# Windowed self-attention, cross-attention with feed-forward, and a second cross-attention layer

A Trainium2 kernel in raw Bass, and a series of changes to it. Each change is traced through the code, then its result is given.

The work is cut into 24 units, three stages of eight batches, and each step of `STEPS` runs a software pipeline over several neighbouring units from one order string. The tensor engine fills two PSUM rings, `aps` with two entries drained by the scalar engine and `dps` with three drained by the vector engine, and `ring_places` gives every item that passes through a ring its place from that same order. Queries and keys are split into three bfloat16 parts, the first by the scalar engine and the other two by GpSimd, stored to DRAM and loaded back as stacked operands, and the scalar engine writes exponentials to `probs`, which the tensor engine multiplies by `vp` into `pv`. GpSimd also applies the norms; for the last stage the scalar engine sums squares into `nsum` and `norm_inputs` turns them into scaled inputs. Counting semaphores such as `act_filled`, `act_emptied`, `squares_summed` and `means_made` order the engines.

## The inputs

The reference program's inputs, by name, type and shape:

~~~text
x: float32 [8, 256, 128]
ctx_1024: float32 [8, 512, 128]
mask_BxS2_bf1: bool [8, 512]
L0_xattn_swq: float32 [128, 128]
L0_xattn_sbq: float32 [128]
L0_xattn_swk: float32 [128, 128]
L0_xattn_sbk: float32 [128]
L0_xattn_swv: float32 [128, 128]
L0_xattn_sbv: float32 [128]
L0_xattn_swo: float32 [128, 128]
L0_xattn_sbo: float32 [128]
L0_xattn_cwq: float32 [128, 128]
L0_xattn_cbq: float32 [128]
L0_xattn_cwk: float32 [128, 128]
L0_xattn_cbk: float32 [128]
L0_xattn_cwv: float32 [128, 128]
L0_xattn_cbv: float32 [128]
L0_xattn_cwo: float32 [128, 128]
L0_xattn_cbo: float32 [128]
L0_xattn_w1: float32 [128, 512]
L0_xattn_b1: float32 [512]
L0_xattn_w2: float32 [512, 128]
L0_xattn_b2: float32 [128]
L0_xattn_g1: float32 [128]
L0_xattn_be1: float32 [128]
L0_xattn_g2: float32 [128]
L0_xattn_be2: float32 [128]
L0_xattn_g3: float32 [128]
L0_xattn_be3: float32 [128]
L1_xattn_Wq: float32 [128, 128]
L1_xattn_Wk: float32 [128, 128]
L1_xattn_Wv: float32 [128, 128]
L1_xattn_Wo: float32 [128, 128]
L1_xattn_g_q: float32 [128]
L1_xattn_g_c: float32 [128]
L1_xattn_g_out: float32 [128]
~~~

## The kernel

This version passes the check below. Parts that the changes do not touch are left out, as marked.

~~~python
from contextlib import ExitStack
import numpy as np
import concourse.bass as bass
from concourse import mybir
ALU = mybir.AluOpType
ACT = mybir.ActivationFunctionType
AX = mybir.AxisListType
F32 = mybir.dt.float32
BF16 = mybir.dt.bfloat16
U8 = mybir.dt.uint8
U32 = mybir.dt.uint32
B, LQ, LK, D, H, FF, WIN = 8, 256, 512, 128, 16, 512, 64
DH = D // H
P = 128
QT = LQ // P
CT_N = LK // P
BLK = WIN
NBLK = LQ // BLK
PAD = BLK
SCALE = float(DH) ** -0.5
NEG = -1.0e30
CAP = 1.0e20
TINY = 1.0e-30
LN_EPS, RMS_EPS = 1e-5, 1e-6
QUADS = H // 4
PAIRS = (3, 2, 1)
NG = sum(PAIRS)
HALF = P // 2
LOCAL = H // 2
ROW_X = DH * NG
ROW_0 = ROW_X + 3
ROW_M = HALF - 3
STACKS = 3
KEYS = (LQ, LK, LK)
TILES = (QUADS, H, H)
MAXT = (QT * QUADS, QT * H, QT * H)
UNITS = 3 * B
class Unit:
    def __init__(self, index):
        self.index = index
        self.stage, self.batch = divmod(index, B)
        self.parity, self.stack = index % 2, index % STACKS
def unit(index):
    return Unit(index) if 0 <= index < UNITS else None
ACT_SMALL = ("XC", "Q", "K", "V", "A", "T", "H")
DVE_SMALL = ("B", "M0", "M1", "D", "O", "F")
FIRST_STEP = "XC Q K"
SECOND_STEP = "XC Q B K X X V M0 X X"
SELF = "S XC B3 S raw Q M1 K X D P0 X A S P1 X M0 O S X V P2"
LAST_SELF = ("X S XC X B3 X S raw Q X M1 D X P0 X K X S A X X P1 X S X M0 X O X X V X P2 X")
CROSS_FFN = ("X S XC X S B3 X S raw Q X S K M1 X H P0a X S D X P0b F X S X S A P1a X S sq0 O X S P1b X S V sq1 X S "
             "M0 P2a X S T sq2 X S P2b X S S P3a S")
CROSS = ("X S XC X S B3 X S raw Q X S K M1 X S P0a X S D X S P0b X S A P1a X S O X S P1b X S V sq0 X S M0 P2a "
         "X S sq1 X S P2b X S T sq2 X S P3a")
LAST_STEP = "B3 raw D A O"
ALL = (0, 1, 2, 3)
SQUARES_OF = {"sq0": (0, 1), "sq1": (2, 3), "sq2": (4, 5)}
class Step:
    def __init__(self, i):
        self.i = i
        self.main, self.nxt, self.n, self.ahead = unit(i), unit(i + 1), unit(i + 2), unit(i + 3)
        self.far = unit(i + 4)
        self.before, self.old = unit(i - 1), unit(i - 2)
        self.ffn, self.ffn_old = (u if u is not None and u.stage == 1 else None for u in (unit(i - 2), unit(i - 3)))
        self.items = [item for item in self.all_items() if item[1] is not None]
    def order(self):
        if self.i < 0:
            return FIRST_STEP if self.i == -2 else SECOND_STEP
        if self.main is None:
            return LAST_STEP
        if self.main.stage == 0:
            return SELF if self.nxt.stage == 0 else LAST_SELF
        return CROSS_FFN if self.ffn_old is not None else CROSS
    def unit_of(self, name):
        if name in ("XC", "Q", "K"):
            return self.n
        if name in ("V", "M0"):
            return self.nxt
        if name == "M1":
            return self.main
        if name in ("D", "A", "O"):
            return self.before
        if name == "B":
            return unit(0)
        return self.ffn if name == "T" else self.ffn_old
    def all_items(self):
        tile = pair = 0
        for name in self.order().split():
            if name == "S":
                yield "scores", self.main, tile
                tile += 1
            elif name == "X":
                yield "maxima", self.nxt, pair
                pair += 1
            elif name == "raw":
                yield "raw", self.before, None
            elif name in SQUARES_OF:
                far = self.far
                yield "squares", far if far is not None and far.stage == 2 else None, SQUARES_OF[name]
            elif name == "B3":
                known = self.before is not None
                yield "values", self.before, (3, ALL if known and self.before.stage == 0 else (2, 3))
            elif name[0] == "P":
                yield "values", self.main, (int(name[1]), {"": ALL, "a": (0, 1), "b": (2, 3)}[name[2:]])
            else:
                yield "act" if name in ACT_SMALL else "dve", self.unit_of(name), name
STEPS = [Step(i) for i in range(-2, UNITS + 1)]
def ring_places():
    act, dve = {}, {}
    for s in STEPS:
        for kind, u, what in s.items:
            if kind == "scores":
                act["S", u.index, what] = len(act)
            elif kind == "maxima":
                dve["X", u.index, 2 * what] = len(dve)
                dve["X", u.index, 2 * what + 1] = len(dve)
            elif kind == "act":
                act[what, u.index] = len(act)
            elif kind == "dve":
                dve[what, u.index] = len(dve)
    return act, dve
ACT_AT, DVE_AT = ring_places()
ACT_RING, DVE_RING = 2, 3
def values_before(u, quad=0, chunk=0):
    done = sum(4 if i < B else 8 for i in range(u.index))
    return done + (quad if u.stage == 0 else 2 * quad + chunk // 2)
def values_after(u):
    return values_before(u) + (4 if u.stage == 0 else 8)
STACK_LOADS = 16 * 4
def mask_loads(u):
    return 32 * ((u.index - u.stack) // STACKS - (2 * B + (u.stack - 2 * B) % STACKS - u.stack) // STACKS + 1)
def two_layer_kernel(nc, a, out):
    with ExitStack() as ctx:
        def sb(name, shape, dt=F32):
            return ctx.enter_context(nc.sbuf_tensor(name, shape, dt))
        def sem(name):
            return ctx.enter_context(nc.semaphore(name))
        aps = ctx.enter_context(nc.psum_tensor("aps", [P, ACT_RING, 1024], F32))
        dps = ctx.enter_context(nc.psum_tensor("dps", [P, DVE_RING, 512], F32))
        pv = ctx.enter_context(nc.psum_tensor("pv", [P, 512], F32))
        kst = [sb(f"kst{i}", [P, LOCAL, LK], BF16) for i in range(STACKS)]
        qst = [sb(f"qst{i}", [P, LOCAL, LQ], BF16) for i in range(STACKS)]
        probs = sb("probs", [P, QUADS, 4 * 1024])
        vp = [sb(f"vp{i}", [P, 4, H, 32]) for i in range(2)]
        xs = sb("xs", [P, B, QT, D])
        xn = sb("xn", [P, QT, D])
        cin = [sb(f"cin{i}", [P, CT_N, D]) for i in range(2)]
        cn = sb("cn", [P, CT_N, D])
        xc = [sb(f"xc{i}", [P, PAD + LQ + LK]) for i in range(2)]
        qf, kf = sb("qf", [P, LQ]), sb("kf", [P, LK])
        qr, kr = sb("qr", [P, LQ]), sb("kr", [P, LK])
        qs, ks = sb("qs", [P, 3, LQ], BF16), sb("ks", [P, 3, LK], BF16)
        negmax = sb("negmax", [P, QT, H])
        mcap = [sb(f"mcap{i}", [P, QT, H // 2]) for i in range(2)]
        mrest = [sb(f"mrest{i}", [P, QT, H // 2]) for i in range(2)]
        msplit = [sb(f"msplit{i}", [P, QT, P], BF16) for i in range(2)]
        mT = [sb(f"mT{i}", [3 * H // 2, LQ], BF16) for i in range(2)]
        raw = sb("raw", [P, 512])
        den, rden = sb("den", [P, 4, 8]), sb("rden", [P, 4, 8])
        att = sb("att", [P, QT, D])
        attT = sb("attT", [P, LQ])
        xb = sb("xb", [P, QT, D])
        nsq, nsum, nms, nrs = sb("nsq", [P, D]), sb("nsum", [P, 6]), sb("nms", [P, 6]), sb("nrs", [P, 6])
        minushalf, spare = sb("minushalf", [P, 8]), sb("spare", [P, 8])
        x2, x2b = sb("x2", [P, QT, D]), [sb(f"x2b{i}", [P, QT, D]) for i in range(2)]
        x2T = sb("x2T", [P, LQ])
        hT = sb("hT", [P, FF // P, LQ])
        class Norm:
            def __init__(self, name):
                self.y, self.z, self.zg = (sb(name + end, [P, QT, D]) for end in ("_y", "_z", "_zg"))
                self.bst, self.bag = sb(name + "_bst", [P, QT, 6]), sb(name + "_bag", [P, QT, 2])
                self.sq, self.ysum = sb(name + "_sq", [P, D]), sb(name + "_ysum", [P, QT])
                self.ms, self.rs = sb(name + "_ms", [P, QT]), sb(name + "_rs", [P, QT])
                self.summed, self.stats = sem(name + "_summed"), sem(name + "_stats")
                self.root, self.normed, self.scaled = sem(name + "_root"), sem(name + "_normed"), sem(name + "_scaled")
        attn_norm, ffn_norm = Norm("attn"), Norm("ffn")
        ident = sb("ident", [P, P])
        identb = sb("identb", [P, P], BF16)
        band = sb("band", [P, P], BF16)
        pick = sb("pick", [P, 72])
        win = sb("win", [P, 9, P])
        w = {f"v{s}": win[:, 3 * s + 2, :] for s in range(2)}
        w["v2"] = sb("w2v", [P, P])[:, :]
        w.update({n + str(s): sb(f"w{s}{n}", [P, P])[:, :] for s in range(3) for n in "qk"})
# ... lines 185 to 198 left out
        qd = nc.dram_tensor("q_parts", [P, NG, LQ], BF16).ap()
        kd = nc.dram_tensor("k_parts", [P, NG, LK], BF16).ap()
        kmd = nc.dram_tensor("key_mask_rows", [B, LK], BF16).ap()
        qd_rows = qd.rearrange("(h d) g q -> (d g) h q", d=DH)
        kd_rows = kd.rearrange("(h d) g q -> (d g) h q", d=DH)
        x_first, first_loaded = sem("x_first"), sem("first_loaded")
        consts_loaded, x_loaded = sem("consts_loaded"), sem("x_loaded")
        stack_zeroed = [sem(f"stack_zeroed{i}") for i in range(STACKS)]
# ... lines 207 to 211 left out
        split_set = sem("split_set")
        qk_weights, v_weights, bias_cols, bias_made = (sem("qk_weights"), sem("v_weights"), sem("bias_cols"),
                                                       sem("bias_made"))
        ctx_loaded = [sem("ctx_loaded0"), sem("ctx_loaded1")]
# ... lines 216 to 228 left out
        SQUARES = QT + CT_N
        def alone(eng):
            eng.sem_inc(waits_passed, 1)
        def rows_in(g, first, last):
            return slice(HALF * g + first, HALF * g + last)
        def halves(t):
            return t.rearrange("p t (g l) -> p t g l", g=2)
        def by_halves(weights):
            return weights.rearrange("p (a b e) -> p b a e", b=2, e=2 * DH)
        def as_halves(weights):
            return weights.rearrange("p (b a e) -> p b a e", b=2, a=QUADS)
        def ctx_loads(u):
            return 16 * ((u.index - B) // 2 + 1)
        def in_cross(u):
            return u.index - B
        def in_last(u):
            return u.index - 2 * B
        def load_rows(eng, i):
# ... lines 247 to 261 left out
        def first_loads():
            yield win[:, :, :], a["w_in"]
            yield cols[:, :], a["columns"]
            for g in range(2):
                yield (qk_cols[rows_in(g, 0, HALF), :],
                       a["columns"][:, 0:4].rearrange("(a b e) n -> a b e n", b=2, e=2 * DH)[:, g, :, :])
        def const_loads():
            yield identb[:, :], a["c_identb"]
            yield band[:, :], a["c_mask_q"][:, 1, :]
            yield wo[:, :, :], a["w_out"]
            yield pick[:, :], a["c_pick"]
            yield rows[:, :, :], a["vectors"].rearrange("(o v) d -> o v d", o=1).to_broadcast([P, 10, D])
            yield w1[:, :], a["L0_xattn_w1"]
            yield w2[:, :, :], a["L0_xattn_w2"].rearrange("(f p) d -> p f d", p=P)
        FIRST = 16 * len(list(first_loads()))
        CONSTS = 16 * len(list(const_loads()))
        STACK_ROWS = 16 * 10
        @block.sync
        def _(sp):
            sp.dma_start(xs[:, 0:2, :, :], a["x"][0:2].rearrange("b (t p) d -> p b t d", p=P)).then_inc(x_first, 16)
            sp.dma_start(ident[:, :], a["c_ident"]).then_inc(x_first, 16)
            for dst, src in first_loads():
                sp.dma_start(dst, src).then_inc(first_loaded, 16)
            for dst, src in const_loads():
                sp.dma_start(dst, src).then_inc(consts_loaded, 16)
            sp.wait_ge(stack_zeroed[1], 2)
            load_rows(sp, 1)
            def load_context(u):
                if u.index >= B + 2:
                    if u.stage == 1 or u.index - 2 < 2 * B:
                        sp.wait_ge(act_filled, ACT_AT["XC", u.index - 2] + 1)
                    else:
                        sp.wait_ge(inputs_normed, in_last(u) - 1)
                sp.dma_start(cin[u.parity][:, :, :], a["ctx_1024"][u.batch].rearrange("(t p) d -> p t d", p=P)
                             ).then_inc(ctx_loaded[u.parity], 16)
            def store_q(n):
                if n.index > 0:
                    sp.wait_ge(stacks_loaded, STACK_LOADS * n.index)
                sp.wait_ge(q_steps, 3 * n.index + 3)
                at = 0
                for count in PAIRS:
                    sp.dma_start(qd[:, at:at + count, :], qs[:, 0:count, :]).then_inc(q_stored, 16)
                    at += count
            def store_k(n):
                nk = KEYS[n.stage]
                sp.wait_ge(k_steps, 3 * n.index + 3)
                at = 0
                for part, count in enumerate(PAIRS):
                    sp.dma_start(kd[:, at:at + count, 0:nk], ks[:, part:part + 1, 0:nk].to_broadcast([P, count, nk])
                                 ).then_inc(k_stored, 16)
                    at += count
            def load_mask(n):
                if n.index >= STACKS:
                    old = unit(n.index - STACKS)
                    sp.wait_ge(act_filled, ACT_AT["S", old.index, TILES[old.stage] - 1] + 1)
                for g in range(2):
                    extra = kst[n.stack][rows_in(g, ROW_X, ROW_0), :, :]
                    if n.stage == 1 and n.batch < STACKS:
                        sp.dma_start(extra, a["c_zeros"]).then_inc(zeros_loaded[n.stack], 16)
                    elif n.stage == 2:
                        src = kmd[n.batch].rearrange("(o p k) -> o p k", o=1, p=1)
                        sp.dma_start(extra[0:1, :, :], src.to_broadcast([1, LOCAL, LK])
                                     ).then_inc(mask_rows[n.stack], 16)
# ... lines 325 to 338 left out
            def store_out(u):
                sp.wait_ge(attn_norm.scaled, u.index + 1)
                sp.dma_start(out[u.batch].rearrange("(t p) d -> p t d", p=P), attn_norm.zg[:, :, :]
                             ).then_inc(out_stored, 16)
            def load_maxima(u, half):
                mine = slice(LOCAL // 2 * half, LOCAL // 2 * half + LOCAL // 2)
                sp.wait_ge(dve_emptied, DVE_AT[f"M{half}", u.index] + 1)
                for g in range(2):
                    sp.dma_start(qst[u.stack][rows_in(g, ROW_M, HALF), mine, :], mT[half][12 * g:12 * g + 12, :]
                                 ).then_inc(mrows_loaded[half], 16)
# ... lines 349 to 380 left out
        def _(pe):
            pe.wait_ge(x_first, 32)
            def act_entry(*key):
                at = ACT_AT[key]
                if at >= ACT_RING:
                    pe.wait_ge(act_emptied, at - ACT_RING + 1)
                return aps[:, at % ACT_RING, :]
            def dve_entry(*key):
                at = DVE_AT[key]
                if at >= DVE_RING:
                    pe.wait_ge(dve_emptied, at - DVE_RING + 1)
                return dps[:, at % DVE_RING, :]
            def one_hot(g):
                return identb[rows_in(g, 0, HALF), HALF * g:HALF * g + BLK]
# ... lines 395 to 460 left out
            def weighted_values(u, quad, chunks):
# ... lines 462 to 467 left out
                for c in chunks:
                    for j in range(4):
# ... lines 470 to 473 left out
                        dst = region * LQ + (c * BLK if u.stage == 0 else 0)
                        mm = nc.tensor.matmul(pv[32 * j:32 * j + 32, dst:dst + n], vp[u.parity][:, c, 4 * quad + j, :],
                                              probs[:, quad, src:src + n], start=(quad == 0 and c == 0),
                                              stop=(quad == QUADS - 1 and c == 3), skip_group_check=True)
                mm.then_inc(pv_done, 1)
            def act_small(name, u):
                dst = act_entry(name, u.index)
                s = u.stage
                x, ct = xc[u.parity][:, 0:PAD + LQ], xc[u.parity][:, PAD + LQ:]
                if name == "XC":
                    if s == 2:
                        pe.wait_ge(inputs_normed, in_last(u) + 1)
                    elif s == 1:
                        pe.wait_ge(x_ready, u.index - B + 1)
                        pe.wait_ge(ctx_loaded[u.parity], ctx_loads(u))
                    elif u.index == 2:
                        pe.wait_ge(x_loaded, 16)
                    for t in range(QT):
                        src = xn[:, t, :] if s == 2 else xs[:, u.batch, t, :]
                        mm = nc.tensor.transpose(dst[:, t * P:(t + 1) * P], src, ident[:, :])
                    if s > 0:
                        for t in range(CT_N):
                            src = cn[:, t, :] if s == 2 else cin[u.parity][:, t, :]
                            mm = nc.tensor.transpose(dst[:, LQ + t * P:LQ + (t + 1) * P], src, ident[:, :])
                elif name == "Q":
                    if u.index == 0:
                        pe.wait_ge(first_loaded, FIRST)
                        pe.wait_ge(qk_weights, 6)
                    pe.wait_ge(act_emptied, ACT_AT["XC", u.index] + 1)
                    mm = nc.tensor.matmul(dst[:, 0:LQ], w[f"q{s}"], x[:, PAD:], start=True, stop=True)
                elif name == "K":
                    pe.wait_ge(act_emptied, ACT_AT["XC", u.index] + 1)
                    mm = nc.tensor.matmul(dst[:, 0:KEYS[s]], w[f"k{s}"], x[:, PAD:] if s == 0 else ct,
                                          start=True, stop=True)
                elif name == "V":
                    if u.index == 0:
                        pe.wait_ge(pads_set, 2)
                        pe.wait_ge(v_weights, 1)
                    pe.wait_ge(act_emptied, ACT_AT["XC", u.index] + 1)
                    for c in range(4):
                        src = x[:, c * BLK:c * BLK + P] if s == 0 else ct[:, c * P:(c + 1) * P]
                        mm = nc.tensor.matmul(dst[:, c * P:(c + 1) * P], src, w[f"v{s}"], start=True, stop=True)
                elif name == "A":
                    pe.wait_ge(dve_emptied, DVE_AT["D", u.index] + 1)
                    for t in range(QT):
                        mm = nc.tensor.transpose(dst[:, t * P:(t + 1) * P], att[:, t, :], ident[:, :])
                elif name == "T":
                    pe.wait_ge(x2_steps, 2 * in_cross(u) + 1)
                    for t in range(QT):
                        mm = nc.tensor.transpose(dst[:, t * P:(t + 1) * P], x2[:, t, :], ident[:, :])
                elif name == "H":
                    pe.wait_ge(act_emptied, ACT_AT["T", u.index] + 1)
                    for f in range(FF // P):
                        mm = nc.tensor.matmul(dst[:, f * LQ:(f + 1) * LQ], w1[:, f * P:(f + 1) * P], x2T[:, :],
                                              start=True, stop=True)
                mm.then_inc(act_filled, 1)
            def dve_small(name, u):
# ... lines 531 to 538 left out
                elif name == "D":
                    pe.wait_ge(raw_copied, u.index + 1)
                    for t in range(QT):
                        for r in range(2):
                            at = (2 * t + r) * 72
                            mm = nc.tensor.matmul(dst[:, at:at + 72], raw[:, r * LQ + t * P:r * LQ + (t + 1) * P],
                                                  pick[:, :], start=True, stop=True)
                elif name == "O":
                    pe.wait_ge(act_emptied, ACT_AT["A", u.index] + 1)
                    for t in range(QT):
                        mm = nc.tensor.matmul(dst[:, t * D:(t + 1) * D], attT[:, t * P:(t + 1) * P], wo[:, s, :],
                                              start=True, stop=True)
                elif name in ("M0", "M1"):
                    half = int(name[1])
                    pe.wait_ge(m_steps[half], 5 * u.index + 5)
# ... lines 554 to 576 left out
        def _(act):
            act.wait_ge(power_set, 1)
            nc.scalar.copy(spare[:, :], minushalf[:, :])
            act.wait_ge(stack_zeroed[0], 2)
            load_rows(act, 0)
            act.wait_ge(first_loaded, FIRST)
            def entry(*key):
                act.wait_ge(act_filled, ACT_AT[key] + 1)
                return aps[:, ACT_AT[key] % ACT_RING, :]
            def exponentials(u, t):
                src = entry("S", u.index, t)
                quad, part = (t, 0) if u.stage == 0 else (t // 4, t % 4)
                if part % 2 == 0 and u.index > 0:
                    old = unit(u.index - 1)
                    act.wait_ge(pv_done, values_before(old, quad, 0 if old.stage == 0 else 2 if u.stage == 0 else part) + 1)
                nc.scalar.activation(probs[:, quad, part * 1024:(part + 1) * 1024], src, ACT.Exp, scale=SCALE
                                     ).then_inc(act_emptied, 1)
            def take(name, u):
                s = u.stage
                src = entry(name, u.index)
                if name == "XC":
                    n = LQ if s == 0 else LQ + LK
                    nc.scalar.copy(xc[u.parity][:, PAD:PAD + n], src[:, 0:n]).then_inc(act_emptied, 1)
                elif name in ("Q", "K"):
                    n = LQ if name == "Q" else KEYS[s]
                    dst, parts, steps, stored = (qf, qs, q_steps, q_stored) if name == "Q" else (kf, ks, k_steps, k_stored)
                    if u.index > 0:
                        act.wait_ge(steps, 3 * u.index)
                        act.wait_ge(stored, 48 * u.index)
                    for to in (dst[:, 0:n], parts[:, 0, 0:n]):
                        if s == 2:
# ... lines 608 to 612 left out
                elif name == "V":
                    if u.index < 2:
                        act.wait_ge(values_set, 2)
                    else:
                        act.wait_ge(pv_done, values_after(unit(u.index - 2)))
                    for gg in range(2):
                        first = 4 * gg
                        ins = nc.scalar.copy(
                            vp[u.parity][:, :, :, :].rearrange("p c (r h) e -> p (c r) h e", r=2)
                            [:, :, first:first + 4, 16 * gg:16 * gg + DH],
                            src[:, 0:512].rearrange("p (c r h d) -> p (c r) h d", c=4, r=2, d=DH)
                            [:, :, first:first + 4, :])
                    ins.then_inc(act_emptied, 1)
                elif name == "A":
                    if u.index > 0:
                        act.wait_ge(dve_filled, DVE_AT["O", u.index - 1] + 1)
                    nc.scalar.copy(attT[:, :], src[:, 0:LQ]).then_inc(act_emptied, 1)
                elif name == "T":
                    nc.scalar.copy(x2T[:, :], src[:, 0:LQ]).then_inc(act_emptied, 1)
                elif name == "H":
                    if u.batch > 0:
                        act.wait_ge(dve_filled, DVE_AT["F", u.index - 1] + 1)
                    for f in range(FF // P):
                        ins = nc.scalar.activation(hT[:, f, :], src[:, f * LQ:(f + 1) * LQ], ACT.Gelu,
                                                   bias=cols[:, 6 + f:7 + f])
                    ins.then_inc(act_emptied, 1)
            def copy_raw(u):
                act.wait_ge(pv_done, values_after(u))
                if u.index > 0:
                    act.wait_ge(dve_filled, DVE_AT["D", u.index - 1] + 1)
                nc.scalar.copy(raw[:, :], pv[:, :]).then_inc(raw_copied, 1)
            def square_inputs(u, which):
                if which[0] == 0:
                    act.wait_ge(x_ready, u.index - B + 1)
                    act.wait_ge(ctx_loaded[u.parity], ctx_loads(u))
                    if u.batch > 0:
                        act.wait_ge(means_made, 2 * in_last(u))
                for k in which:
                    src = xs[:, u.batch, k, :] if k < QT else cin[u.parity][:, k - QT, :]
                    if in_last(u) * SQUARES + k > 0:
                        act.wait_ge(squares_summed, in_last(u) * SQUARES + k)
                    nc.scalar.activation(nsq[:, :], src, ACT.Square, accum_out=nsum[:, k:k + 1]
                                         ).then_inc(squares_summed, 1)
            for s in STEPS:
                for kind, u, what in s.items:
                    if kind == "scores":
                        exponentials(u, what)
                    elif kind == "act":
                        take(what, u)
                    elif kind == "raw":
                        copy_raw(u)
                    elif kind == "squares":
                        square_inputs(u, what)
        @block.vector
        def _(dve):
            nc.vector.memset(minushalf[:, :], -0.5).then_inc(power_set, 1)
            nc.vector.memset(zero[:, :], 0.0).then_inc(zero_set, 1)
            nc.vector.memset(kst[2][:, :, :].bitcast(U32), 0).then_inc(stack_zeroed[2], 1)
            nc.vector.memset(qst[2][:, :, :].bitcast(U32), 0).then_inc(stack_zeroed[2], 1)
            dve.wait_ge(first_loaded, FIRST)
            for s in range(3):
                for i, n in enumerate("qk"):
                    dst, src = as_halves(w[n + str(s)]), by_halves(win[:, 3 * s + i, :])
                    if s == 2:
                        ins = nc.vector.tensor_scalar(dst, src, cols[:, 4 + i:5 + i], None, ALU.mult)
                    else:
                        ins = nc.vector.tensor_copy(dst, src)
                    ins.then_inc(qk_weights, 1)
            nc.vector.tensor_scalar(w["v2"], win[:, 8, :], cols[:, 5:6], None, ALU.mult).then_inc(v_weights, 1)
            for i in range(2):
                nc.vector.memset(xc[i][:, 0:PAD], 0.0).then_inc(pads_set, 1)
            dve.wait_ge(zero_set, 1)
            for s in range(2):
                nc.vector.tensor_scalar(bvb[:, s, :], zero[:, :], cols[:, 10 + s:11 + s], None, ALU.add
                                        ).then_inc(bias_cols, 1)
            for i in range(2):
# ... lines 689 to 696 left out
            def make_key_mask():
                dve.wait_ge(mask_loaded, 16)
                nc.vector.tensor_scalar(kmask[:, :], kmu[:, :], -NEG, NEG, ALU.mult, ALU.add).then_inc(mask_made, 1)
            def entry(*key):
                dve.wait_ge(dve_filled, DVE_AT[key] + 1)
                return dps[:, DVE_AT[key] % DVE_RING, :]
# ... lines 703 to 716 left out
            def take(name, u):
                s = u.stage
                src = entry(name, u.index)
                if name == "B":
                    dve.wait_ge(consts_loaded, CONSTS)
                    nc.vector.tensor_tensor(bo2[0][:, :], src[:, 0:D], bob[0], ALU.add).then_inc(bias_made, 1)
                    nc.vector.tensor_tensor(bo2[1][:, :], src[:, D:2 * D], bob[1], ALU.add).then_inc(dve_emptied, 1)
                elif name == "D":
                    both = src[:, 0:4 * 72].rearrange("p (g c) -> p g c", g=4)
# ... lines 726 to 731 left out
                    nc.vector.tensor_tensor(
                        att[:, :, :].rearrange("p t (r h d) -> p (t r) h d", r=2, d=DH),
                        both[:, :, 0:64].rearrange("p g (h d) -> p g h d", d=DH),
                        rden[:, :, :].rearrange("p g (h o) -> p g h o", o=1).to_broadcast([P, 4, 8, DH]),
                        ALU.mult).then_inc(dve_emptied, 1)
                elif name in ("M0", "M1"):
                    half = int(name[1])
# ... lines 739 to 769 left out
            for s in STEPS:
                if s.i == 1:
                    make_key_mask()
                for kind, u, what in s.items:
# ... lines 774 to 776 left out
                    elif kind == "dve":
                        take(what, u)
        @block.gpsimd
        def _(pool):
            for i in range(2):
                nc.gpsimd.memset(kst[i][:, :, :].bitcast(U32), 0).then_inc(stack_zeroed[i], 1)
                nc.gpsimd.memset(qst[i][:, :, :].bitcast(U32), 0).then_inc(stack_zeroed[i], 1)
            for i in range(2):
                nc.gpsimd.memset(msplit[i][:, :, :], 0.0).then_inc(split_set, 1)
            pool.wait_ge(split_set, 2)
            pool.wait_ge(power_set, 1)
            def rows_of(t):
                return t.rearrange("p (o d) -> p o d", o=1).to_broadcast([P, QT, D])
            def split_maxima(u, half):
                steps, cap, rest = m_steps[half], halves(mcap[half][:, :, :]), halves(mrest[half][:, :, :])
                last = MAXT[u.stage] // 2 * (half + 1) - 1
                pool.wait_ge(dve_emptied, DVE_AT["X", u.index, last] + 1)
                if u.index > 0:
                    pool.wait_ge(dve_filled, DVE_AT[f"M{half}", u.index - 1] + 1)
                alone(pool)
                src = halves(negmax[:, :, H // 2 * half:H // 2 * (half + 1)])
                parts = msplit[half][:, :, 0:3 * H // 2].rearrange("p t (g i l) -> p t g i l", g=2, i=3)
                part = [parts[:, :, :, i, :] for i in range(3)]
                nc.gpsimd.tensor_scalar(cap, src, CAP, None, ALU.min).then_inc(steps, 1)
                nc.gpsimd.tensor_scalar(part[0], src, CAP, None, ALU.min).then_inc(steps, 1)
                pool.wait_ge(steps, 5 * u.index + 2)
                nc.gpsimd.tensor_tensor(rest, cap, part[0], ALU.subtract).then_inc(steps, 1)
                nc.gpsimd.tensor_tensor(part[1], cap, part[0], ALU.subtract).then_inc(steps, 1)
                pool.wait_ge(steps, 5 * u.index + 4)
                nc.gpsimd.tensor_tensor(part[2], rest, part[1], ALU.subtract).then_inc(steps, 1)
            def norm_inputs(u):
                pool.wait_ge(squares_summed, SQUARES * (in_last(u) + 1))
                alone(pool)
                nc.gpsimd.tensor_scalar(nms[:, :], nsum[:, :], 1.0 / D, RMS_EPS, ALU.mult, ALU.add
                                        ).then_inc(means_made, 1)
                pool.wait_ge(means_made, 2 * in_last(u) + 1)
                nc.gpsimd.tensor_tensor(nrs[:, :], nms[:, :], minushalf[:, 0:SQUARES], ALU.pow
                                        ).then_inc(means_made, 1)
                pool.wait_ge(means_made, 2 * in_last(u) + 2)
                pool.wait_ge(act_filled, ACT_AT["XC", u.index - 1] + 1)
                alone(pool)
                r = nrs[:, :].rearrange("p (t o) -> p t o", o=1).to_broadcast([P, SQUARES, D])
                nc.gpsimd.tensor_tensor(xn[:, :, :], xs[:, u.batch, :, :], r[:, 0:QT, :], ALU.mult)
                nc.gpsimd.tensor_tensor(cn[:, :, :], cin[u.parity][:, :, :], r[:, QT:, :], ALU.mult
                                        ).then_inc(inputs_normed, 1)
            def split(u, src, rest, parts, n, name, steps):
                pool.wait_ge(act_emptied, ACT_AT[name, u.index] + 1)
                nc.gpsimd.tensor_tensor(rest[:, 0:n], src[:, 0:n], parts[:, 0, 0:n], ALU.subtract).then_inc(steps, 1)
                nc.gpsimd.tensor_tensor(parts[:, 1, 0:n], src[:, 0:n], parts[:, 0, 0:n], ALU.subtract
                                        ).then_inc(steps, 1)
                pool.wait_ge(steps, 3 * u.index + 2)
                nc.gpsimd.tensor_tensor(parts[:, 2, 0:n], rest[:, 0:n], parts[:, 1, 0:n], ALU.subtract
                                        ).then_inc(steps, 1)
            def residual(u):
                if u.index > 0:
# ... lines 832 to 839 left out
                if u.stage < 2:
                    ins = nc.gpsimd.tensor_tensor(xb[:, :, :], xs[:, u.batch, :, :], rows_of(bo2[u.stage][:, :]),
                                                  ALU.add)
                else:
                    ins = nc.gpsimd.tensor_copy(xb[:, :, :], xs[:, u.batch, :, :])
                ins.then_inc(xb_ready, 1)
            def root(chain, u, count):
                pool.wait_ge(chain.stats, QT * count + QT)
                alone(pool)
                if u.stage == 2:
                    nc.gpsimd.tensor_scalar(chain.ms[:, :], chain.ysum[:, :], 1.0 / D, RMS_EPS, ALU.mult, ALU.add
                                            ).then_inc(chain.root, 1)
                else:
                    src = chain.bag[:, :, 1:2].rearrange("p t o -> p (t o)")
                    nc.gpsimd.tensor_scalar(chain.ms[:, :], src, LN_EPS, None, ALU.add).then_inc(chain.root, 1)
                pool.wait_ge(chain.root, 2 * count + 1)
                nc.gpsimd.tensor_tensor(chain.rs[:, :], chain.ms[:, :], minushalf[:, 0:QT], ALU.pow
                                        ).then_inc(chain.root, 1)
                pool.wait_ge(chain.root, 2 * count + 2)
            def layer_norm(chain, u, count, g, dst, ready):
                root(chain, u, count)
                for t in range(QT):
                    nc.gpsimd.tensor_scalar(chain.z[:, t, :], chain.y[:, t, :], chain.bag[:, t, 0:1],
                                            chain.rs[:, t:t + 1], ALU.subtract, ALU.mult).then_inc(chain.normed, 1)
                pool.wait_ge(chain.normed, QT * count + QT)
                nc.gpsimd.tensor_tensor(chain.zg[:, :, :], chain.z[:, :, :], rows_of(gam[g]), ALU.mult
                                        ).then_inc(chain.scaled, 1)
                pool.wait_ge(chain.scaled, count + 1)
                nc.gpsimd.tensor_tensor(dst[:, :, :], chain.zg[:, :, :], rows_of(bet[g]), ALU.add
                                        ).then_inc(ready, 1)
            def finish_attention(u):
                chain = attn_norm
                if u.stage == 2:
                    if u.batch > 0:
                        pool.wait_ge(out_stored, 16 * u.batch)
                    root(chain, u, u.index)
                    for t in range(QT):
                        nc.gpsimd.tensor_scalar(chain.z[:, t, :], chain.y[:, t, :], chain.rs[:, t:t + 1], None,
                                                ALU.mult).then_inc(chain.normed, 1)
                    pool.wait_ge(chain.normed, QT * u.index + QT)
                    nc.gpsimd.tensor_tensor(chain.zg[:, :, :], chain.z[:, :, :], rows_of(gam[3]), ALU.mult
# ... lines 881 to 883 left out
                else:
# ... lines 885 to 889 left out
                    pool.wait_ge(x2_steps, 2 * in_cross(u) + 1)
                    nc.gpsimd.tensor_tensor(x2b[u.parity][:, :, :], x2[:, :, :], rows_of(b2b), ALU.add).then_inc(x2_steps, 1)
            for s in STEPS:
                if s.main is not None:
# ... lines 894 to 941 left out
def kernel(**inputs):
# ... lines 943 to 947 left out
    def take(*names):
        return [np.asarray(given.pop(n)) for n in names]
# ... lines 950 to 961 left out
    for name, value in given.items():
        value = np.ascontiguousarray(value)
        arrays[f"in_{name}_dram"] = value
        args[name] = nc.dram_tensor(f"in_{name}_dram", value.shape, _mybir.dt.from_np(value.dtype),
                                    kind="ExternalInput").ap()
    out = nc.dram_tensor("out_0_dram", (B, LQ, D), F32, kind="ExternalOutput").ap()
# ... lines 968 to 971 left out
~~~

## The check

Each version is built for the chip and then run in the instruction-level simulator with its race detector on. The run must end, and the outputs must be finite and agree with the reference within bounds. A version can fail by a data race (a PSUM bank conflict among them), a semaphore race, a deadlock, NaN or inf, wrong values, a read of memory that it has not written, or a refusal by the build. The simulator fills memory that was never written with NaN and refuses most reads of bytes that still belong to an earlier tile.

## Change 1, to the kernel above

~~~diff
--- before.py
+++ after.py
@@ -496,13 +496,14 @@
                             src = cn[:, t, :] if s == 2 else cin[u.parity][:, t, :]
                             mm = nc.tensor.transpose(dst[:, LQ + t * P:LQ + (t + 1) * P], src, ident[:, :])
                 elif name == "Q":
-                    if u.index == 0:
-                        pe.wait_ge(first_loaded, FIRST)
-                        pe.wait_ge(qk_weights, 6)
                     pe.wait_ge(act_emptied, ACT_AT["XC", u.index] + 1)
+                    if u.batch == 0:
+                        pe.wait_ge(qk_weights, 2 * s + 1)
                     mm = nc.tensor.matmul(dst[:, 0:LQ], w[f"q{s}"], x[:, PAD:], start=True, stop=True)
                 elif name == "K":
                     pe.wait_ge(act_emptied, ACT_AT["XC", u.index] + 1)
+                    if u.batch == 0:
+                        pe.wait_ge(qk_weights, 2 * s + 2)
                     mm = nc.tensor.matmul(dst[:, 0:KEYS[s]], w[f"k{s}"], x[:, PAD:] if s == 0 else ct,
                                           start=True, stop=True)
                 elif name == "V":
~~~

In `act_small`, the change removes the tensor engine's waits on `first_loaded` and on all six `qk_weights` increments, and makes `Q` and `K` of each stage's first batch wait on `qk_weights` for their own matrix. Two things are to be checked: whether each `qk_weights` threshold implies that the matrix then read is written, and whether `V`'s reads of `win` stay ordered after the `first_loaded` transfers.

The vector engine writes the six matrices in one double loop, `for s in range(3):` around `enumerate("qk")`, each ending in `ins.then_inc(qk_weights, 1)`. The order q0, k0, q1, k1, q2, k2 gives counts 1 to 6. `Q` waits for `2 * s + 1`, so 1, 3, 5; `K` waits for 2, 4, 6. The Trainium skill's "PSUM — Partial Sum Buffer" makes VectorE's queue strict FIFO and an attached increment fire on completion, so each count covers its matrix. Later batches stand behind batch 0's wait on the tensor engine. The writes need only memsets and `first_loaded` before them, so no wait circles back.

`w["v0"]` and `w["v1"]` are slices of `win`, filled by one of the four `first_loads` transfers; `FIRST` is 64. `V` of unit 0 keeps `pe.wait_ge(v_weights, 1)`. That increment sits on the `tensor_scalar` writing `w["v2"]`, issued after `dve.wait_ge(first_loaded, FIRST)`. Count 1 therefore means that all four transfers have landed, and every later `V` follows unit 0's.

Verdict: it passes the check.

Result: the version passed the check.

## Change 2, to the kernel above

This one passes the check and is taken as given; a later change starts from it.

~~~diff
--- before.py
+++ after.py
@@ -46,12 +46,16 @@
 DVE_SMALL = ("B", "M0", "M1", "D", "O", "F")
 FIRST_STEP = "XC Q K"
 SECOND_STEP = "XC Q B K X X V M0 X X"
-SELF = "S XC B3 S raw Q M1 K X D P0 X A S P1 X M0 O S X V P2"
-LAST_SELF = ("X S XC X B3 X S raw Q X M1 D X P0 X K X S A X X P1 X S X M0 X O X X V X P2 X")
-CROSS_FFN = ("X S XC X S B3 X S raw Q X S K M1 X H P0a X S D X P0b F X S X S A P1a X S sq0 O X S P1b X S V sq1 X S "
-             "M0 P2a X S T sq2 X S P2b X S S P3a S")
-CROSS = ("X S XC X S B3 X S raw Q X S K M1 X S P0a X S D X S P0b X S A P1a X S O X S P1b X S V sq0 X S M0 P2a "
-         "X S sq1 X S P2b X S T sq2 X S P3a")
+SELF = "XC B3 Q raw K M1 S D S X P0 X V A P1 S M0 X S P2 X O"
+LAST_SELF = "XC S M1 K V B3 S X raw X Q X X X S P0 X P1 X P2 X S X X M0 X X D X X A X O X"
+CROSS_FFN = ("S X XC X S B3 S X Q X S raw sq0 M1 K X H X D X P0a A X P0b X S S F S X S P1a S X S P1b S X M0 S O "
+             "sq1 V X S sq2 P2a X T S P2b X S S X P3a")
+CROSS = ("XC S X B3 S X raw Q X K X S P0a X S M1 S D S X P0b S X S P1a X S S X P1b X sq0 V X A M0 S O S X S "
+         "P2a S X P2b X sq1 S S X T sq2 P3a X")
+NEXT_SELF = "XC B3 Q raw K M1 S D S X P0 X V A P1 S M0 X S P2 X O"
+FIRST_CROSS = ("XC S X B3 S X raw Q X K X S P0a X S M1 S D S X P0b S X S P1a X S S X P1b X sq0 V X A M0 S O S X S "
+               "P2a S X P2b X sq1 S S X T sq2 P3a X")
+LAST_CROSS = "S B3 S raw M1 S P0a S D S S P0b A S S P1a O S S P1b S S P2a S S P2b S S P3a"
 LAST_STEP = "B3 raw D A O"
 ALL = (0, 1, 2, 3)
 SQUARES_OF = {"sq0": (0, 1), "sq1": (2, 3), "sq2": (4, 5)}
@@ -160,7 +164,7 @@
         att = sb("att", [P, QT, D])
         attT = sb("attT", [P, LQ])
         xb = sb("xb", [P, QT, D])
-        nsq, nsum, nms, nrs = sb("nsq", [P, D]), sb("nsum", [P, 6]), sb("nms", [P, 6]), sb("nrs", [P, 6])
+        nsq, nsum, nms, nrs = sb("nsq", [P, D]), [sb(f"nsum{i}", [P, 6]) for i in range(2)], sb("nms", [P, 6]), sb("nrs", [P, 6])
         minushalf, spare = sb("minushalf", [P, 8]), sb("spare", [P, 8])
         x2, x2b = sb("x2", [P, QT, D]), [sb(f"x2b{i}", [P, QT, D]) for i in range(2)]
         x2T = sb("x2T", [P, LQ])
@@ -644,14 +648,15 @@
             def square_inputs(u, which):
                 if which[0] == 0:
                     act.wait_ge(x_ready, u.index - B + 1)
+                    if u.batch > 1:
+                        act.wait_ge(means_made, 2 * in_last(u) - 2)
+                if which[0] == QT:
                     act.wait_ge(ctx_loaded[u.parity], ctx_loads(u))
-                    if u.batch > 0:
-                        act.wait_ge(means_made, 2 * in_last(u))
                 for k in which:
                     src = xs[:, u.batch, k, :] if k < QT else cin[u.parity][:, k - QT, :]
                     if in_last(u) * SQUARES + k > 0:
                         act.wait_ge(squares_summed, in_last(u) * SQUARES + k)
-                    nc.scalar.activation(nsq[:, :], src, ACT.Square, accum_out=nsum[:, k:k + 1]
+                    nc.scalar.activation(nsq[:, :], src, ACT.Square, accum_out=nsum[u.parity][:, k:k + 1]
                                          ).then_inc(squares_summed, 1)
             for s in STEPS:
                 for kind, u, what in s.items:
@@ -807,7 +812,7 @@
             def norm_inputs(u):
                 pool.wait_ge(squares_summed, SQUARES * (in_last(u) + 1))
                 alone(pool)
-                nc.gpsimd.tensor_scalar(nms[:, :], nsum[:, :], 1.0 / D, RMS_EPS, ALU.mult, ALU.add
+                nc.gpsimd.tensor_scalar(nms[:, :], nsum[u.parity][:, :], 1.0 / D, RMS_EPS, ALU.mult, ALU.add
                                         ).then_inc(means_made, 1)
                 pool.wait_ge(means_made, 2 * in_last(u) + 1)
                 nc.gpsimd.tensor_tensor(nrs[:, :], nms[:, :], minushalf[:, 0:SQUARES], ALU.pow
~~~

## Change 3, to the kernel above

~~~diff
--- before.py
+++ after.py
@@ -644,9 +644,10 @@
             def square_inputs(u, which):
                 if which[0] == 0:
                     act.wait_ge(x_ready, u.index - B + 1)
+                    if u.batch > 1:
+                        act.wait_ge(means_made, 2 * in_last(u) - 2)
+                if which[0] == QT:
                     act.wait_ge(ctx_loaded[u.parity], ctx_loads(u))
-                    if u.batch > 0:
-                        act.wait_ge(means_made, 2 * in_last(u))
                 for k in which:
                     src = xs[:, u.batch, k, :] if k < QT else cin[u.parity][:, k - QT, :]
                     if in_last(u) * SQUARES + k > 0:
~~~

In `square_inputs`, the change makes the `means_made` wait two counts lower and skips it for batch 1, and moves the `ctx_loaded` wait to the group starting at `QT`. Two things are to be checked: whether every read of `cin` still follows its `ctx_loaded` wait, and whether `norm_inputs` of the previous unit has read `nsum` before `square_inputs` writes it again.

The squares come as `sq0`, `sq1`, `sq2`, with `which` equal to (0, 1), (2, 3), (4, 5). `src` is `xs` for `k < QT`, so `sq0` touches no `cin`. `which[0] == QT` is true for `sq1`, which makes the first `cin` read, and `sq2` follows on the same queue. Every `cin` read stays behind its `ctx_loaded` wait.

`norm_inputs` of unit 16 reads all six columns of `nsum` once `squares_summed` is 6, and that read's completion brings `means_made` to 1. Unit 17 is batch 1, so `u.batch > 1` is false. Its first square waits for `x_ready` at 10 and `squares_summed` at 6, the scalar engine's own count. The same sixth increment frees the GpSimd read and the write through `accum_out=nsum[:, k:k + 1]`. `inputs_normed`, which `norm_inputs` also raises, gates `XC` of unit 16 one step later.

Unit 18 waits for `means_made` at 2, while unit 17's read is counted at 3: the same gap, met later. Unit 17's write of `nsum` races with unit 16's read.

Verdict: it fails with a data race.

Result: the version failed with a data race.

~~~text
RaceCondition: Single-core race (core 0)
WRITE(nsum) without proper synchronization with prior op READ(nsum) which is Pool instruction #354, but this WRITE is only synchronized with Pool instructions through #334.
Prior Instruction I-11338 :  PL TensorScalarPtr out=[dt.float32@nms_set:[[6, 128], [1, 6]]] in=[dt.float32@nsum_set:[[6, 128], [1, 6]], 0.0078125, 0.000001] op0=AluOpType.mult reverse0=False op1=AluOpType.add reverse1=False apply_transpose=False is_tensor_scalar_addr=False is_scalar_tensor_tensor=False is_tensor_tensor_scan=False negate_second_output=False  update:S[means_made]++1
[cut]
~~~

## Change 4, on top of change 2

~~~diff
--- before.py
+++ after.py
@@ -73,7 +73,9 @@
         if self.main is None:
             return LAST_STEP
         if self.main.stage == 0:
-            return SELF if self.nxt.stage == 0 else LAST_SELF
+            return SELF if self.n.stage == 0 else NEXT_SELF if self.nxt.stage == 0 else LAST_SELF
+        if self.main.index in (B, UNITS - 1):
+            return FIRST_CROSS if self.main.index == B else LAST_CROSS
         return CROSS_FFN if self.ffn_old is not None else CROSS
     def unit_of(self, name):
         if name in ("XC", "Q", "K"):
@@ -164,7 +166,7 @@
         att = sb("att", [P, QT, D])
         attT = sb("attT", [P, LQ])
         xb = sb("xb", [P, QT, D])
-        nsq, nsum, nms, nrs = sb("nsq", [P, D]), [sb(f"nsum{i}", [P, 6]) for i in range(2)], sb("nms", [P, 6]), sb("nrs", [P, 6])
+        nsq, nsum, nms, nrs = sb("nsq", [P, D]), sb("nsum", [P, 6]), sb("nms", [P, 6]), sb("nrs", [P, 6])
         minushalf, spare = sb("minushalf", [P, 8]), sb("spare", [P, 8])
         x2, x2b = sb("x2", [P, QT, D]), [sb(f"x2b{i}", [P, QT, D]) for i in range(2)]
         x2T = sb("x2T", [P, LQ])
@@ -656,7 +658,7 @@
                     src = xs[:, u.batch, k, :] if k < QT else cin[u.parity][:, k - QT, :]
                     if in_last(u) * SQUARES + k > 0:
                         act.wait_ge(squares_summed, in_last(u) * SQUARES + k)
-                    nc.scalar.activation(nsq[:, :], src, ACT.Square, accum_out=nsum[u.parity][:, k:k + 1]
+                    nc.scalar.activation(nsq[:, :], src, ACT.Square, accum_out=nsum[:, k:k + 1]
                                          ).then_inc(squares_summed, 1)
             for s in STEPS:
                 for kind, u, what in s.items:
@@ -812,7 +814,7 @@
             def norm_inputs(u):
                 pool.wait_ge(squares_summed, SQUARES * (in_last(u) + 1))
                 alone(pool)
-                nc.gpsimd.tensor_scalar(nms[:, :], nsum[u.parity][:, :], 1.0 / D, RMS_EPS, ALU.mult, ALU.add
+                nc.gpsimd.tensor_scalar(nms[:, :], nsum[:, :], 1.0 / D, RMS_EPS, ALU.mult, ALU.add
                                         ).then_inc(means_made, 1)
                 pool.wait_ge(means_made, 2 * in_last(u) + 1)
                 nc.gpsimd.tensor_tensor(nrs[:, :], nms[:, :], minushalf[:, 0:SQUARES], ALU.pow
~~~

The change selects `NEXT_SELF`, `FIRST_CROSS` and `LAST_CROSS` for their steps, and returns `nsum` to one buffer while leaving the waits in `square_inputs` as they are. Two things are to be checked: whether those waits order each write of `nsum` after the previous unit's read in `norm_inputs`, and whether `LAST_CROSS` issues every score tile before the values that read its `probs`.

All last-stage units now share one six-column `nsum`; in the version it starts from, `u.parity` gave units 16 and 17 separate ones. `norm_inputs` of unit 16 reads all six columns once `squares_summed` is 6, and that read brings `means_made` to 1. Unit 17, squared in step 13 under `CROSS_FFN`, is batch 1, so `u.batch > 1` skips the `means_made` wait. What remains is `x_ready` at 10 for `sq0`, `ctx_loaded` for `sq1`, whose load waits for `XC` of unit 15, and `squares_summed` at 6 + k, the scalar engine's own count. None of these counts the read, so `accum_out=nsum[:, k:k + 1]` for the `cin` columns races with it. From unit 18 the threshold reaches only the norm two units back, the same gap met later.

`LAST_CROSS` holds sixteen `S`. Before `P0a`, `P0b`, `P1a`, `P1b`, `P2a`, `P2b`, `P3a` stand 3, 6, 8, 10, 12, 14, 16 of them, against 2, 4, 6, 8, 10, 12, 14 needed; `B3` of `LAST_STEP` takes the rest. That place holds.

Verdict: it fails with a data race.

Result: the version failed with a data race.

~~~text
RaceCondition: Single-core race (core 0)
WRITE(nsum) without proper synchronization with prior op READ(nsum) which is Pool instruction #354, but this WRITE is only synchronized with Pool instructions through #353.
Prior Instruction I-11338 :  PL TensorScalarPtr out=[dt.float32@nms_set:[[6, 128], [1, 6]]] in=[dt.float32@nsum_set:[[6, 128], [1, 6]], 0.0078125, 0.000001] op0=AluOpType.mult reverse0=False op1=AluOpType.add reverse1=False apply_transpose=False is_tensor_scalar_addr=False is_scalar_tensor_tensor=False is_tensor_tensor_scan=False negate_second_output=False  update:S[means_made]++1
[cut]
~~~
